# A change to a kernel

A Trainium2 kernel in raw Bass for eight cores. Each change is traced through the code before it is run; then its result is given, and at the end why.

## The inputs

From the reference program:

~~~python
kernel_name = 'mk_seq_postln_d1_jaxref_1024_aa1f2e'
def setup_inputs(seed: int = 0):
    np.random.seed(seed)
    _w = jnp.asarray
    def _L0_attn_setup():
        import jax, jax.numpy as jnp
        import numpy as np
        B, T, D = (8, 2048, 1024)
        K_SIZE = 1024
        key = jax.random.key(seed)
        ks = jax.random.split(key, 4)
        s = 0.02
        return {'minibatch': jax.random.normal(ks[0], (B, T, D), dtype=jnp.float32), 'Wq': jax.random.normal(ks[1], (D, K_SIZE), dtype=jnp.float32) * s, 'bq': jnp.zeros((K_SIZE,), dtype=jnp.float32), 'Wk': jax.random.normal(ks[2], (D, K_SIZE), dtype=jnp.float32) * s, 'bk': jnp.zeros((K_SIZE,), dtype=jnp.float32), 'Wv': jax.random.normal(ks[3], (D, D), dtype=jnp.float32) * s, 'bv': jnp.zeros((D,), dtype=jnp.float32)}
    _L0_attn_in = _L0_attn_setup()
    def _L0_ffn_setup():
        import jax, jax.numpy as jnp
        import numpy as np
        D_MODEL = 1024
        M = 64
        INNER = 16
        key = jax.random.key(seed)
        ks = jax.random.split(key, 9)
        def init(k, shape, fan_in):
            bound = 1.0 / np.sqrt(fan_in)
            return jax.random.uniform(k, shape, jnp.float32, -bound, bound)
        x = jax.random.normal(ks[0], (16, 4096, D_MODEL), dtype=jnp.float32)
        Win = init(ks[1], (D_MODEL, M), D_MODEL)
        bin_ = init(ks[2], (M,), D_MODEL)
        W1 = init(ks[3], (M, INNER), 1)
        b1 = init(ks[4], (M, INNER), 1)
        W2 = init(ks[5], (M, INNER), INNER)
        b2 = init(ks[6], (M,), INNER)
        Wout = init(ks[7], (M, D_MODEL), M)
        bout = init(ks[8], (D_MODEL,), M)
        return {'x': x, 'Win': Win, 'bin_': bin_, 'W1': W1, 'b1': b1, 'W2': W2, 'b2': b2, 'Wout': Wout, 'bout': bout}
    _L0_ffn_in = _L0_ffn_setup()
    _d = {
        "L0_attn_minibatch": _L0_attn_in["minibatch"],
        "L0_attn_Wq": _L0_attn_in["Wq"],
        "L0_attn_bq": _L0_attn_in["bq"],
        "L0_attn_Wk": _L0_attn_in["Wk"],
        "L0_attn_bk": _L0_attn_in["bk"],
        "L0_attn_Wv": _L0_attn_in["Wv"],
        "L0_attn_bv": _L0_attn_in["bv"],
        "L0_ffn_Win": _L0_ffn_in["Win"],
        "L0_ffn_bin_": _L0_ffn_in["bin_"],
        "L0_ffn_W1": _L0_ffn_in["W1"],
        "L0_ffn_b1": _L0_ffn_in["b1"],
        "L0_ffn_W2": _L0_ffn_in["W2"],
        "L0_ffn_b2": _L0_ffn_in["b2"],
        "L0_ffn_Wout": _L0_ffn_in["Wout"],
        "L0_ffn_bout": _L0_ffn_in["bout"],
    }
    _x0 = _d["L0_attn_minibatch"]
    _d["L0_attn_minibatch"] = jax.random.normal(jax.random.fold_in(jax.random.key(seed), 1), (8, 2048, 1024), dtype=_x0.dtype)
    del _x0
    return _d
~~~

## The kernel

This version passes the check below.

~~~python
import numpy as np
import concourse.bass as bass
import concourse.mybir as mybir
from concourse.bass_utils import run_bass_kernel_spmd
from contextlib import ExitStack
F32 = mybir.dt.float32
BF16 = mybir.dt.bfloat16
AF = mybir.ActivationFunctionType
ALU = mybir.AluOpType
AX = mybir.AxisListType
T, D = 2048, 1024
NT, NDC = 16, 8
M, INNER = 64, 16
NXS = 8
VS = D + M
CW = [T - 128 * jc for jc in range(NT)]
COFF = [sum(CW[:jc]) for jc in range(NT)]
PTOT = sum(CW)
NCH = [2 if w > 1024 else 1 for w in CW]
CH0 = [sum(NCH[:jc]) for jc in range(NT)]
LATE = 12
NRA = 5
BANK6, BANK7 = 6 * 512, 7 * 512
def chunk(jc, c):
    return COFF[jc] + 1024 * c, min(1024, CW[jc] - 1024 * c)
def big_slots():
    slot, n = {}, 0
    for s in range(LATE):
        for c in range(NCH[s]):
            slot["s", s, c] = n % 3
            n += 1
        slot["k", 4 + s] = n % 3
        n += 1
        if s >= 1:
            slot["r", s - 1] = n % 3
            n += 1
        if s >= 3:
            slot["o", s - 3] = n % 3
            n += 1
    slot["o", 9] = 2
    for s in range(LATE, NT + 1):
        if s < NT:
            slot["s", s, 0] = 2
        slot["r", s - 1] = s % 2
        slot["o", s - 2] = 2
    slot["o", 15] = 1
    return slot
SLOT = big_slots()
BASE = [0, 1024, 2048]
def build_nc(debug=False):
    nc = bass.Bass("TRN2", target_bir_lowering=False)
    def din(name, shape):
        return nc.dram_tensor(name, shape, F32, kind="ExternalInput").ap()
    x_h = din("x", [T, D])
    xt_h = din("xt", [D, T])
    wqT_h = din("wqT", [D, D])
    wkT_h = din("wkT", [D, D])
    wv_h = din("wv", [D, D])
    wvT_h = din("wvT", [D, D])
    bq_h = din("bqT", [128, 8])
    bk_h = din("bkT", [128, 8])
    bv_h = din("bvT", [128, 8])
    bvb_h = din("bvb", [128, D])
    win_h = din("win", [D, M])
    bin_h = din("bin2", [128, 1])
    w1c_h = din("w1c", [128, 8])
    b1c_h = din("b1c", [128, 8])
    w2d_h = din("w2d", [128, 8 * M])
    b2c_h = din("b2c", [M, 1])
    wout_h = din("wout", [M, D])
    boutr_h = din("boutr", [1, D])
    mask_h = din("mask", [128, 128])
    ident_h = din("ident", [128, 128])
    z_h = nc.dram_tensor("z", [T, D], F32, kind="ExternalOutput").ap()
    left, right, sems = ExitStack(), ExitStack(), ExitStack()
    def sbl(name, shape, dtype):
        return left.enter_context(nc.sbuf_tensor(name + "_sb", shape, dtype, side="left"))
    def sem(name):
        return sems.enter_context(nc.semaphore(name))
    ps = left.enter_context(nc.psum_tensor("ps", [128, 4096], F32))
    xT = sbl("xT", [128, NDC * T], BF16)
    Kp = sbl("Kp", [128, NDC * T], BF16)
    V = sbl("V", [128, NT * VS], BF16)
    P = sbl("P", [128, PTOT], BF16)
    B = sbl("B", [128, NDC * D], BF16)
    bvb = sbl("bvb", [128, D], BF16)
    mask = sbl("mask", [128, 128], BF16)
    ident = sbl("ident", [128, 128], BF16)
    onesm = sbl("onesm", [128, 128], BF16)
    winc = sbl("winc", [128, NDC * M], BF16)
    winc2 = sbl("winc2", [128, NDC * M], BF16)
    WU = sbl("WU", [128, NDC * 65], BF16)
    w2d = sbl("w2d", [128, 8 * M], BF16)
    wout = sbl("wout", [M + 1, D], BF16)
    w1c = sbl("w1c", [128, 8], F32)
    b1c = sbl("b1c", [128, 8], F32)
    b1x = sbl("b1x", [128, 8], F32)
    bin2 = sbl("bin2", [128, 1], F32)
    b2c = sbl("b2c", [M, 1], F32)
    b2x = sbl("b2x", [M, 1], F32)
    nb1 = sbl("nb1", [128, 8], F32)
    b1h = sbl("b1h", [128, 8], BF16)
    bq = sbl("bq", [128, 8], BF16)
    bk = sbl("bk", [128, 8], BF16)
    bv = sbl("bv", [128, 8], BF16)
    bvw = sbl("bvw", [128, M], F32)
    w_s = sbl("w_s", [128, 8], F32)
    qk_s = sbl("qk_s", [128, 1], F32)
    c_s = sbl("c_s", [128, 16], F32)
    eps = sbl("eps", [128, 1], F32)
    nm0 = sbl("nm0", [128, 16], F32)
    nm1 = sbl("nm1", [128, 16], F32)
    nmr = sbl("nmr", [128, 16], F32)
    eb = sbl("eb", [128, 32], F32)
    S_s = sbl("S_s", [128, 32], F32)
    f0 = sbl("f0", [128, 16], F32)
    St = sbl("St", [128, 16], F32)
    R1 = sbl("R1", [128, 16], F32)
    R0 = sbl("R0", [128, 16], F32)
    ysum = sbl("ysum", [128, 32], F32)
    nmean = sbl("nmean", [128, 32], F32)
    ssq = sbl("ssq", [128, 32], F32)
    lnv = sbl("lnv", [128, 32], F32)
    rstd = sbl("rstd", [128, 32], F32)
    sb2 = sbl("sb2", [128, 2 * 128], BF16)
    gTs = sbl("gTs", [M + 1, 2 * 128], BF16)
    r1 = ExitStack()
    wv = r1.enter_context(nc.sbuf_tensor("wv_sb", [128, NDC * D], BF16, side="right"))
    wkT = r1.enter_context(nc.sbuf_tensor("wkT_sb", [128, NDC * D], BF16, side="right"))
    wqT = r1.enter_context(nc.sbuf_tensor("wqT_sb", [128, NDC * D], BF16, side="right"))
    wvf = Kp[:, :].bitcast(F32)
    x0f = P[:, 0:8192].bitcast(F32)
    wvT = P[:, 8192:16384]
    bvrep = P[:, 16384:17408]
    bkrep = Kp[:, 0:D]
    winf = B[:, 0:2 * NDC * M].bitcast(F32)
    sWv = [sem(f"sWv{k}") for k in range(8)]
    sX0 = [sem(f"sX0_{k}") for k in range(8)]
    sX1 = [sem(f"sX1_{k}") for k in range(4)]
    sX2, sX3, sWk, sWq, sBv, sWvT = sem("sX2"), sem("sX3"), sem("sWk"), sem("sWq"), sem("sBv"), sem("sWvT")
    sCst, sFfn, sFb, sWin, sZst = sem("sCst"), sem("sFfn"), sem("sFb"), sem("sWin"), sem("sZst")
    sXs = [sem(f"sXs{k}") for k in range(NXS)]
    pV, pCs, pB, pW, pU, pK, pVw = (sem("pV"), sem("pCs"), sem("pB"), sem("pW"), sem("pU"),
                                    sem("pK"), sem("pVw"))
    pS, pSp, pR, pT, pG, pO = sem("pS"), sem("pSp"), sem("pR"), sem("pT"), sem("pG"), sem("pO")
    vX0, vV, vRep, vWc, vWu, vU, vVw, vSet, vOne = (
        sem("vX0"), sem("vV"), sem("vRep"), sem("vWc"), sem("vWu"), sem("vU"), sem("vVw"),
        sem("vSet"), sem("vOne"))
    vB1, vH, pB2 = sem("vB1"), sem("vH"), sem("pB2")
    vMax, vMin, vEb, vSum, vRc, vR0, vSc = (sem("vMax"), sem("vMin"), sem("vEb"), sem("vSum"),
                                            sem("vRc"), sem("vR0"), sem("vSc"))
    vY, vNm, vS, vG, vZp, vNm2, vZ = (sem("vY"), sem("vNm"), sem("vS"), sem("vG"), sem("vZp"),
                                      sem("vNm2"), sem("vZ"))
    aWv, aB, aK, aEx, aF0, aSq, aLn, aRs, aH, aSq2, aLn2, aRs2 = (
        sem("aWv"), sem("aB"), sem("aK"), sem("aEx"), sem("aF0"), sem("aSq"), sem("aLn"),
        sem("aRs"), sem("aH"), sem("aSq2"), sem("aLn2"), sem("aRs2"))
    emptied = {}
    def pair(k):
        return ps[:, k * 1024:(k + 1) * 1024]
    csum = ps[:, BANK6:BANK6 + 64]
    bvwp = ps[:, BANK6 + 64:BANK6 + 128]
    wp, up, qkp = BANK6 + 128, BANK6 + 136, BANK6 + 144
    VWP = (2 * 1024, 2 * 1024 + 512, BANK6 + 256)
    VWT = ((0, 7), (7, 7), (14, 2))
    with nc.Block() as block:
        xT3 = xT[:, :].rearrange("p (c t) -> p c t", c=NDC)
        xt3 = xt_h.rearrange("(c p) t -> p c t", p=128)
        V3 = V[:, :].rearrange("p (t v) -> p t v", t=NT)
        WU3 = WU[:, :].rearrange("p (c m) -> p c m", c=NDC)
        @block.gpsimd
        def _(g):
            g.wait_ge(sX0[5], 16)
            g.dma_start(out=bvb[:, :], in_=bvb_h).then_inc(sBv, 16)
            for k in range(4):
                g.dma_start(out=xT3[:, 2 * k:2 * k + 2, 512:1024],
                            in_=xt3[:, 2 * k:2 * k + 2, 512:1024]).then_inc(sX1[k], 16)
            g.dma_start(out=xT3[:, :, 1024:1536], in_=xt3[:, :, 1024:1536]).then_inc(sX2, 16)
            g.dma_start(out=xT3[:, :, 1536:2048], in_=xt3[:, :, 1536:2048]).then_inc(sX3, 16)
            g.dma_start(out=bq[:, :], in_=bq_h).then_inc(sCst, 16)
            g.dma_start(out=bk[:, :], in_=bk_h).then_inc(sCst, 16)
            g.dma_start(out=bv[:, :], in_=bv_h).then_inc(sCst, 16)
            g.dma_start(out=wkT[:, :].rearrange("p (c o) -> p c o", c=NDC),
                        in_=wkT_h.rearrange("(c p) o -> p c o", p=128)).then_inc(sWk, 16)
            g.dma_start(out=wqT[:, :].rearrange("p (c o) -> p c o", c=NDC),
                        in_=wqT_h.rearrange("(c p) o -> p c o", p=128)).then_inc(sWq, 16)
            g.dma_start(out=wvT.rearrange("p (c o) -> p c o", c=NDC),
                        in_=wvT_h.rearrange("(c p) o -> p c o", p=128)).then_inc(sWvT, 16)
            g.dma_start(out=mask[:, :], in_=mask_h).then_inc(sFfn, 16)
            g.dma_start(out=ident[:, :], in_=ident_h).then_inc(sFfn, 16)
            g.dma_start(out=w2d[:, :], in_=w2d_h).then_inc(sFfn, 16)
            g.dma_start(out=wout[0:M, :], in_=wout_h).then_inc(sFfn, 16)
            g.dma_start(out=wout[M:M + 1, :], in_=boutr_h).then_inc(sFfn, 16)
        @block.tensor
        def _(t):
            def vmm(tt, vt, kc, k):
                return t.matmul(ps[:, k * 1024 + vt * 512:k * 1024 + vt * 512 + 512],
                                xT[:, kc * T + tt * 128:kc * T + tt * 128 + 128],
                                wv[:, kc * D + vt * 512:kc * D + vt * 512 + 512],
                                start=(kc == 0), stop=(kc == 7))
            for kc in range(6):
                t.wait_ge(vX0, kc + 1)
                t.wait_ge(aWv, kc + 1)
                for tt in range(4):
                    for vt in range(2):
                        vmm(tt, vt, kc, tt)
            t.wait_ge(vX0, 8)
            t.wait_ge(aWv, 8)
            for tt in range(4):
                for vt in range(2):
                    for kc in (6, 7):
                        ins = vmm(tt, vt, kc, tt)
                ins.then_inc(pV, 1)
            for h in range(2):
                for kc in range(NDC):
                    if h == 0 and kc % 2 == 0:
                        t.wait_ge(sX1[kc // 2], 16)
                    for tt in (4 + 2 * h, 5 + 2 * h):
                        if kc == 0:
                            t.wait_ge(vV, tt - 4 + 1)
                        for vt in range(2):
                            ins = vmm(tt, vt, kc, tt - 4)
                        if kc == 7:
                            ins.then_inc(pV, 1)
            for tt in range(8, 16):
                if tt == 8:
                    t.wait_ge(sX2, 16)
                if tt == 12:
                    t.wait_ge(sX3, 16)
                k = (tt - 8) % 3
                t.wait_ge(vV, 4 + k + 1 if tt < 11 else tt - 3 + 1)
                for vt in range(2):
                    for kc in range(NDC):
                        ins = vmm(tt, vt, kc, k)
                ins.then_inc(pV, 1)
                if tt == 9:
                    t.wait_ge(vV, 8)
                    t.wait_ge(vOne, 2)
                    t.wait_ge(sWin, 16)
                    for kc in range(NDC):
                        ins = t.matmul(csum, onesm[:, :], winc2[:, kc * M:(kc + 1) * M],
                                       start=(kc == 0), stop=(kc == 7))
                    ins.then_inc(pCs, 1)
            t.wait_ge(sWk, 16)
            t.wait_ge(sWq, 16)
            t.wait_ge(sCst, 48)
            t.wait_ge(vWc, 1)
            for dc in range(NDC):
                k = (8 + dc) % 3
                if dc < 3:
                    t.wait_ge(vV, 14 + dc)
                else:
                    t.wait_ge(aB, dc - 2)
                for h in range(2):
                    for kc in range(NDC):
                        o = k * 1024 + h * 512
                        ins = t.matmul(ps[:, o:o + 512],
                                       wkT[:, kc * D + dc * 128:kc * D + dc * 128 + 128],
                                       wqT[:, kc * D + h * 512:kc * D + h * 512 + 512],
                                       start=(kc == 0), stop=(kc == 7))
                ins.then_inc(pB, 1)
                for kc in range(NDC):
                    t.matmul(ps[:, wp + dc:wp + dc + 1],
                             wqT[:, kc * D + dc * 128:kc * D + dc * 128 + 128],
                             bk[:, kc:kc + 1], start=(kc == 0), stop=(kc == 7))
                for kc in range(NDC):
                    t.matmul(ps[:, up + dc:up + dc + 1],
                             wkT[:, kc * D + dc * 128:kc * D + dc * 128 + 128],
                             bq[:, kc:kc + 1], start=(kc == 0), stop=(kc == 7))
            t.wait_ge(vRep, 2)
            for kc in range(NDC):
                t.matmul(ps[:, qkp:qkp + 1], bkrep[:, kc * 128:(kc + 1) * 128],
                         bq[:, kc:kc + 1], start=(kc == 0), stop=(kc == 7))
            t.wait_ge(vWc, 2)
            for kc in range(NDC):
                ins = t.matmul(bvwp, bvrep[:, kc * 128:(kc + 1) * 128],
                               winc[:, kc * M:(kc + 1) * M], start=(kc == 0), stop=(kc == 7))
            ins.then_inc(pW, 1)
            t.wait_ge(sWvT, 16)
            for dc in range(NDC):
                for kc in range(NDC):
                    ins = t.matmul(ps[:, BANK7 + dc * M:BANK7 + (dc + 1) * M],
                                   wvT[:, kc * D + dc * 128:kc * D + dc * 128 + 128],
                                   winc[:, kc * M:(kc + 1) * M], start=(kc == 0), stop=(kc == 7))
            ins.then_inc(pU, 1)
            for u in range(4):
                k = (1, 2, 0, 1)[u]
                if u == 0:
                    t.wait_ge(aB, 8)
                if u == 3:
                    t.wait_ge(aK, 2)
                for h in range(2):
                    oc = 2 * u + h
                    for kc in range(NDC):
                        ins = t.matmul(ps[:, k * 1024 + h * 512:k * 1024 + h * 512 + 512],
                                       B[:, kc * D + oc * 128:kc * D + oc * 128 + 128],
                                       xT[:, kc * T:kc * T + 512],
                                       start=(kc == 0), stop=(kc == 7))
                ins.then_inc(pK, 1)
            t.wait_ge(vU, 2)
            t.wait_ge(aK, 4)
            t.wait_ge(vWu, 4)
            for n in range(3):
                t0, nt = VWT[n]
                for tt in range(t0, t0 + nt):
                    o = VWP[n] + (tt - t0) * 65
                    for kc in range(NDC):
                        ins = t.matmul(ps[:, o:o + 65],
                                       xT[:, kc * T + tt * 128:kc * T + tt * 128 + 128],
                                       WU[:, kc * 65:kc * 65 + 65],
                                       start=(kc == 0), stop=(kc == 7))
                ins.then_inc(pVw, 1)
        emptied[0] = (aK, 6)
        emptied[1] = (aK, 8)
        emptied[2] = (vVw, 4)
        @block.vector
        def _(v):
            v.memset(onesm[:, :], -1.0 / D).then_inc(vOne, 1)
            v.memset(eps[:, :], 1e-5).then_inc(vSet, 1)
            v.memset(gTs[M:M + 1, :], 1.0).then_inc(vSet, 1)
            for kc in range(NDC):
                v.wait_ge(sX0[kc], 16)
                v.tensor_copy(xT3[:, kc, 0:512], x0f[:, kc * 512:(kc + 1) * 512]).then_inc(vX0, 1)
            v.wait_ge(sBv, 16)
            def vevac(tt, k):
                v.wait_ge(pV, tt + 1)
                v.tensor_tensor(V3[:, tt, 0:D], pair(k), bvb[:, :], ALU.add).then_inc(vV, 1)
            for tt in range(4):
                vevac(tt, tt)
            v.wait_ge(sWin, 16)
            v.tensor_copy(winc2[:, :], winf).then_inc(vOne, 1)
            for tt in range(4, 8):
                vevac(tt, tt - 4)
            for tt in range(8, 16):
                vevac(tt, (tt - 8) % 3)
                if tt == 10:
                    v.wait_ge(pCs, 1)
                    v.tensor_tensor(winc[:, :].rearrange("p (c m) -> p c m", c=NDC),
                                    winf.rearrange("p (c m) -> p c m", c=NDC),
                                    csum.unsqueeze(1).to_broadcast([128, NDC, M]),
                                    ALU.add).then_inc(vWc, 1)
                    v.wait_ge(vWc, 1)
                    v.tensor_scalar(winc2[:, :], winc[:, :], 2.0, None, ALU.mult).then_inc(vWc, 1)
            v.wait_ge(sFb, 64)
            v.scalar_tensor_tensor(b1x[:, :], w1c[:, :], bin2[:, 0:1], b1c[:, :],
                                   ALU.mult, ALU.add).then_inc(vB1, 1)
            v.wait_ge(vB1, 1)
            v.tensor_scalar(nb1[:, :], b1x[:, :], -1.0, None, ALU.mult).then_inc(vB1, 1)
            v.tensor_copy(b1h[:, :], b1x[:, :]).then_inc(vB1, 1)
            v.wait_ge(sCst, 48)
            v.tensor_copy(bkrep.rearrange("p (c m) -> p c m", c=NDC),
                          bk[:, :].unsqueeze(2).to_broadcast([128, NDC, 128])).then_inc(vRep, 1)
            v.tensor_copy(bvrep.rearrange("p (c m) -> p c m", c=NDC),
                          bv[:, :].unsqueeze(2).to_broadcast([128, NDC, 128])).then_inc(vRep, 1)
            v.wait_ge(pW, 1)
            v.tensor_copy(w_s[:, :], ps[:, wp:wp + 8]).then_inc(vWu, 1)
            v.tensor_copy(WU3[:, :, 64:65], ps[:, up:up + 8].unsqueeze(2)).then_inc(vWu, 1)
            v.tensor_copy(qk_s[:, :], ps[:, qkp:qkp + 1]).then_inc(vWu, 1)
            v.tensor_copy(bvw[:, :], bvwp).then_inc(vWu, 1)
            v.wait_ge(pU, 1)
            v.tensor_copy(WU3[:, :, 0:M],
                          ps[:, BANK7:BANK7 + 512].rearrange("p (c m) -> p c m", c=NDC)
                          ).then_inc(vU, 2)
            v.wait_ge(vWu, 4)
            for n in range(3):
                t0, nt = VWT[n]
                src = ps[:, VWP[n]:VWP[n] + nt * 65].rearrange("p (t m) -> p t m", t=nt)
                v.wait_ge(pVw, n + 1)
                v.tensor_scalar(c_s[:, t0:t0 + nt].unsqueeze(2), src[:, :, 64:65], qk_s[:, 0:1],
                                None, ALU.add).then_inc(vVw, 1)
                v.tensor_tensor(V3[:, t0:t0 + nt, D:VS], src[:, :, 0:M],
                                bvw[:, :].unsqueeze(1).to_broadcast([128, nt, M]),
                                ALU.add).then_inc(vVw, 1)
        def k_evac(a, n, k):
            nt, u = n // 4, n % 4
            a.wait_ge(pK, n + 1)
            for h in range(2):
                oc = 2 * u + h
                a.activation(Kp[:, oc * T + nt * 512:oc * T + nt * 512 + 512],
                             ps[:, k * 1024 + h * 512:k * 1024 + h * 512 + 512],
                             AF.Identity, bias=w_s[:, oc:oc + 1], scale=1.0).then_inc(aK, 1)
        @block.scalar
        def _(a):
            for kc in range(NDC):
                a.wait_ge(sWv[kc], 16)
                a.activation(wv[:, kc * D:(kc + 1) * D], wvf[:, kc * D:(kc + 1) * D],
                             AF.Identity).then_inc(aWv, 1)
            for dc in range(NDC):
                a.wait_ge(pB, dc + 1)
                a.activation(B[:, dc * D:(dc + 1) * D], pair((8 + dc) % 3),
                             AF.Identity).then_inc(aB, 1)
            a.wait_ge(vWu, 1)
            for u in range(4):
                k_evac(a, u, (1, 2, 0, 1)[u])
        @block.sync
        def _(s):
            for kc in range(NDC):
                s.dma_start(out=wvf[:, kc * D:(kc + 1) * D],
                            in_=wv_h[kc * 128:(kc + 1) * 128, :]).then_inc(sWv[kc], 16)
                s.dma_start(out=x0f[:, kc * 512:(kc + 1) * 512],
                            in_=xt_h[kc * 128:(kc + 1) * 128, 0:512]).then_inc(sX0[kc], 16)
            s.dma_start(out=winf.rearrange("p (c m) -> p c m", c=NDC),
                        in_=win_h.rearrange("(c p) m -> p c m", p=128)).then_inc(sWin, 16)
            s.dma_start(out=w1c[:, :], in_=w1c_h).then_inc(sFb, 16)
            s.dma_start(out=b1c[:, :], in_=b1c_h).then_inc(sFb, 16)
            s.dma_start(out=bin2[:, :], in_=bin_h).then_inc(sFb, 16)
            s.dma_start(out=b2c[:, :], in_=b2c_h).then_inc(sFb, 16)
        r1.close()
        def sbr(name, shape, dtype):
            return right.enter_context(nc.sbuf_tensor(name + "_sb", shape, dtype, side="right"))
        xs = sbr("xs", [128, NXS * D], F32)
        HT = sbr("HT", [128, 2 * D], BF16)
        junk = sbr("junk", [128, D], BF16)
        def xsl(it):
            return xs[:, (it % NXS) * D:(it % NXS + 1) * D]
        sp_ps = ps[:, BANK6:BANK6 + M]
        st_ps = ps[:, BANK7:BANK7 + 128]
        s2_ps = ps[:, BANK6 + 128:BANK6 + 256]
        def sb_tok(it):
            return sb2[:, (it % 2) * 128:(it % 2 + 1) * 128]
        g_ps = ps[0:M, BANK7 + 128:BANK7 + 256]
        @block.tensor
        def _(t):
            def into(k, done):
                t.wait_ge(*emptied[k])
                emptied[k] = done
            def score(jc, c):
                off, w = chunk(jc, c)
                i0 = jc * 128 + 1024 * c
                k = SLOT["s", jc, c]
                into(k, (aEx, CH0[jc] + c + 1))
                if c == 0 and jc % 4 == 0:
                    t.wait_ge(aK, 2 * jc + 8)
                for s0 in range(0, w, 512):
                    sw = min(512, w - s0)
                    diag = c == 0 and s0 == 0
                    for kc in range(NDC):
                        ins = t.matmul(ps[:, BASE[k] + s0:BASE[k] + s0 + sw],
                                       Kp[:, kc * T + jc * 128:kc * T + jc * 128 + 128],
                                       xT[:, kc * T + i0 + s0:kc * T + i0 + s0 + sw],
                                       start=(kc == 0), stop=(kc == 7 and not diag))
                    if diag:
                        ins = t.matmul(ps[:, BASE[k]:BASE[k] + 128], ident[:, :], mask[:, :],
                                       start=False, stop=True)
                ins.then_inc(pS, 1)
            def kprime(n):
                nt, u = n // 4, n % 4
                k = SLOT["k", n]
                into(k, (aK, 2 * n + 2))
                for h in range(2):
                    oc = 2 * u + h
                    for kc in range(NDC):
                        ins = t.matmul(ps[:, k * 1024 + h * 512:k * 1024 + h * 512 + 512],
                                       B[:, kc * D + oc * 128:kc * D + oc * 128 + 128],
                                       xT[:, kc * T + nt * 512:kc * T + nt * 512 + 512],
                                       start=(kc == 0), stop=(kc == 7))
                ins.then_inc(pK, 1)
            def read_s(it):
                if it == 0:
                    t.wait_ge(vVw, 6)
                else:
                    t.wait_ge(vS, it)
                for kc in range(NDC):
                    t.matmul(sp_ps, xT[:, kc * T + it * 128:kc * T + it * 128 + 128],
                             winc2[:, kc * M:(kc + 1) * M], start=(kc == 0), stop=False)
                for jc in range(it + 1):
                    o = COFF[jc] + (it - jc) * 128
                    ins = t.matmul(sp_ps, P[:, o:o + 128], V[:, jc * VS + D:(jc + 1) * VS],
                                   start=False, stop=(jc == it))
                ins.then_inc(pSp, 1)
            def read_v(it, vt, lo, hi):
                k = SLOT["r", it]
                if vt == 0 and lo == 0:
                    into(k, (vY, it + 1))
                for jc in range(lo, hi):
                    if vt == 0 and jc == it:
                        t.wait_ge(vSc, CH0[it] + NCH[it])
                    o = COFF[jc] + (it - jc) * 128
                    ins = t.matmul(ps[:, k * 1024 + vt * 512:k * 1024 + vt * 512 + 512],
                                   P[:, o:o + 128],
                                   V[:, jc * VS + vt * 512:jc * VS + vt * 512 + 512],
                                   start=(jc == 0), stop=(jc == it))
                if vt == 1 and hi == it + 1:
                    ins.then_inc(pR, 1)
            def ffn_t(it):
                t.wait_ge(vS, it + 1)
                if it == 0:
                    t.wait_ge(vB1, 4)
                t.matmul(s2_ps, sb_tok(it), ident[:, :], start=True, stop=True)
                t.matmul(st_ps, sb_tok(it), ident[:, :], start=True, stop=True).then_inc(pT, 1)
            def ffn_g(it):
                t.wait_ge(aH, NRA * (it + 1))
                t.wait_ge(vH, (8 - NRA) * (it + 1))
                for k in range(8):
                    ins = t.matmul(g_ps, w2d[:, k * M:(k + 1) * M],
                                   HT[:, (it % 2) * D + k * 128:(it % 2) * D + (k + 1) * 128],
                                   start=(k == 0), stop=(k == 7))
                ins.then_inc(pG, 1)
            def ffn_o(it):
                k = SLOT["o", it]
                t.wait_ge(vG, it + 1)
                into(k, (vZp, it + 1))
                for vt in range(2):
                    ins = t.matmul(ps[:, k * 1024 + vt * 512:k * 1024 + vt * 512 + 512],
                                   gTs[:, (it % 2) * 128:(it % 2 + 1) * 128],
                                   wout[:, vt * 512:(vt + 1) * 512], start=True, stop=True)
                ins.then_inc(pO, 1)
            t.wait_ge(sFfn, 16 * 5)
            t.wait_ge(vSet, 2)
            t.wait_ge(vB1, 3)
            for k in range(NRA, 8):
                ins = t.matmul(ps[0:M, BANK7:BANK7 + 1], w2d[:, k * M:(k + 1) * M], b1h[:, k:k + 1],
                               start=(k == NRA), stop=(k == 7))
            ins.then_inc(pB2, 1)
            for s in range(LATE):
                for c in range(NCH[s]):
                    score(s, c)
                kprime(4 + s)
                if s == LATE - 1:
                    ffn_g(s - 3)
                if s >= 1:
                    read_v(s - 1, 0, 0, s)
                if s == LATE - 1:
                    ffn_o(s - 3)
                    ffn_t(s - 2)
                elif s >= 3:
                    ffn_g(s - 3)
                if s >= 1:
                    read_v(s - 1, 1, 0, s)
                if s == LATE - 1:
                    ffn_g(s - 2)
                if s >= 1:
                    read_s(s - 1)
                if s == LATE - 1:
                    ffn_o(s - 2)
                else:
                    if s >= 3:
                        ffn_o(s - 3)
                    if s >= 2:
                        ffn_t(s - 2)
            for s in range(LATE, NT + 1):
                read_v(s - 1, 0, 0, s)
                if s < NT:
                    score(s, 0)
                ffn_t(s - 2)
                read_v(s - 1, 1, 0, s)
                ffn_g(s - 2)
                read_s(s - 1)
                ffn_o(s - 2)
            ffn_t(15)
            ffn_g(15)
            ffn_o(15)
        @block.vector
        def _(v):
            def smax(jc, c):
                off, w = chunk(jc, c)
                n = CH0[jc] + c
                b = BASE[SLOT["s", jc, c]]
                v.wait_ge(pS, n + 1)
                dst = (nm0, nm1)[c]
                v.tensor_reduce(dst[:, jc:jc + 1], ps[:, b:b + w],
                                AX.X, ALU.max, negate=True).then_inc(vMax, 1)
                if c == 1:
                    v.wait_ge(vMax, n + 1)
                    v.tensor_tensor(nmr[:, jc:jc + 1], nm0[:, jc:jc + 1], nm1[:, jc:jc + 1],
                                    ALU.min).then_inc(vMin, 1)
                    v.wait_ge(vMin, jc + 1)
                    src = nmr
                else:
                    v.wait_ge(vMax, n + 1)
                    src = nm0
                if jc == 0 and c == 0:
                    v.wait_ge(vVw, 6)
                v.scalar_tensor_tensor(eb[:, 2 * jc + c:2 * jc + c + 1], src[:, jc:jc + 1],
                                       c_s[:, jc:jc + 1], c_s[:, jc:jc + 1],
                                       ALU.subtract, ALU.add).then_inc(vEb, 1)
            def scale(jc):
                if NCH[jc] == 2:
                    v.wait_ge(aF0, jc + 1)
                    v.wait_ge(aEx, CH0[jc] + 2)
                    v.scalar_tensor_tensor(St[:, jc:jc + 1], S_s[:, 2 * jc:2 * jc + 1],
                                           f0[:, jc:jc + 1], S_s[:, 2 * jc + 1:2 * jc + 2],
                                           ALU.mult, ALU.add).then_inc(vSum, 1)
                    v.wait_ge(vSum, jc + 1)
                    v.reciprocal(R1[:, jc:jc + 1], St[:, jc:jc + 1]).then_inc(vRc, 1)
                    v.wait_ge(vRc, jc + 1)
                    v.tensor_tensor(R0[:, jc:jc + 1], R1[:, jc:jc + 1], f0[:, jc:jc + 1],
                                    ALU.mult).then_inc(vR0, 1)
                    off, w = chunk(jc, 1)
                    v.tensor_scalar(P[:, off:off + w], P[:, off:off + w], R1[:, jc:jc + 1],
                                    1.0 / 32.0, ALU.mult, ALU.mult).then_inc(vSc, 1)
                    v.wait_ge(vR0, jc + 1)
                    off, w = chunk(jc, 0)
                    v.tensor_scalar(P[:, off:off + w], P[:, off:off + w], R0[:, jc:jc + 1],
                                    1.0 / 32.0, ALU.mult, ALU.mult).then_inc(vSc, 1)
                else:
                    v.wait_ge(aEx, CH0[jc] + 1)
                    v.reciprocal(R1[:, jc:jc + 1], S_s[:, 2 * jc:2 * jc + 1]).then_inc(vRc, 1)
                    v.wait_ge(vRc, jc + 1)
                    off, w = chunk(jc, 0)
                    v.tensor_scalar(P[:, off:off + w], P[:, off:off + w], R1[:, jc:jc + 1],
                                    1.0 / 32.0, ALU.mult, ALU.mult).then_inc(vSc, 1)
            def resid(it):
                v.wait_ge(sXs[it % NXS], 16 * (it // NXS + 1))
                v.wait_ge(pR, it + 1)
                v.scalar_tensor_tensor(xsl(it), xsl(it), 2.0, pair(SLOT["r", it]),
                                       ALU.mult, ALU.add,
                                       accum_out=ysum[:, it:it + 1]).then_inc(vY, 1)
                v.wait_ge(vY, it + 1)
                v.tensor_scalar(nmean[:, it:it + 1], ysum[:, it:it + 1], -1.0 / D, None,
                                ALU.mult).then_inc(vNm, 1)
            def sev(it):
                v.wait_ge(aRs, it + 1)
                v.wait_ge(pSp, it + 1)
                if it >= 2:
                    v.wait_ge(pT, it - 1)
                v.tensor_scalar(sb_tok(it).rearrange("p (h m) -> p h m", h=2),
                                sp_ps.unsqueeze(1).to_broadcast([128, 2, M]),
                                rstd[:, it:it + 1], None, ALU.mult).then_inc(vS, 1)
            def gev(it):
                v.wait_ge(pG, it + 1)
                if it >= 2:
                    v.wait_ge(pO, it - 1)
                v.tensor_scalar(gTs[0:M, (it % 2) * 128:(it % 2) * 128 + 128], g_ps,
                                b2x[:, 0:1], None, ALU.add).then_inc(vG, 1)
            def vrelu(it):
                v.wait_ge(pT, it + 1)
                if it >= 2:
                    v.wait_ge(pG, it - 1)
                for k in range(NRA, 8):
                    v.tensor_scalar(HT[:, (it % 2) * D + k * 128:(it % 2) * D + (k + 1) * 128],
                                    s2_ps, w1c[:, k:k + 1], nb1[:, k:k + 1],
                                    ALU.mult, ALU.max).then_inc(vH, 1)
            def zpre(it):
                v.wait_ge(pO, it + 1)
                v.scalar_tensor_tensor(xsl(it), xsl(it), rstd[:, it:it + 1],
                                       pair(SLOT["o", it]), ALU.mult, ALU.add,
                                       accum_out=ysum[:, 16 + it:17 + it]).then_inc(vZp, 1)
                v.wait_ge(vZp, it + 1)
                v.tensor_scalar(nmean[:, 16 + it:17 + it], ysum[:, 16 + it:17 + it], -1.0 / D,
                                None, ALU.mult).then_inc(vNm2, 1)
            def norm2(it):
                v.wait_ge(aRs2, it + 1)
                v.tensor_scalar(xsl(it), xsl(it), nmean[:, 16 + it:17 + it],
                                rstd[:, 16 + it:17 + it], ALU.add, ALU.mult).then_inc(vZ, 1)
            v.wait_ge(pB2, 1)
            v.tensor_tensor(b2x[:, :], b2c[:, :], ps[0:M, BANK7:BANK7 + 1],
                            ALU.add).then_inc(vB1, 1)
            v.wait_ge(vB1, 4)
            for s in range(LATE):
                if s >= 3:
                    vrelu(s - 3)
                if s >= 2:
                    resid(s - 2)
                if s >= 4:
                    zpre(s - 4)
                smax(s, 0)
                if s >= 2:
                    sev(s - 2)
                if NCH[s] == 2:
                    smax(s, 1)
                if s == LATE - 1:
                    gev(s - 3)
                if s >= 4:
                    norm2(s - 4)
                scale(s)
                if s == LATE - 1:
                    vrelu(s - 2)
                    zpre(s - 3)
                    gev(s - 2)
                elif s >= 3:
                    gev(s - 3)
            for s in range(LATE, NT + 1):
                resid(s - 2)
                zpre(s - 3)
                sev(s - 2)
                vrelu(s - 2)
                if s < NT:
                    smax(s, 0)
                norm2(s - 4)
                if s < NT:
                    scale(s)
                gev(s - 2)
            resid(15)
            zpre(14)
            sev(15)
            vrelu(15)
            norm2(13)
            gev(15)
            zpre(15)
            norm2(14)
            norm2(15)
        @block.scalar
        def _(a):
            def sexp(jc, c):
                off, w = chunk(jc, c)
                n = CH0[jc] + c
                b = BASE[SLOT["s", jc, c]]
                a.wait_ge(vEb, n + 1)
                a.activation(P[:, off:off + w], ps[:, b:b + w], AF.Exp,
                             bias=eb[:, 2 * jc + c:2 * jc + c + 1], scale=1.0,
                             accum_out=S_s[:, 2 * jc + c:2 * jc + c + 1]).then_inc(aEx, 1)
                if c == 1:
                    a.activation(f0[:, jc:jc + 1], nm0[:, jc:jc + 1], AF.Exp,
                                 bias=nmr[:, jc:jc + 1], scale=-1.0).then_inc(aF0, 1)
            def stat1(it):
                a.wait_ge(vNm, it + 1)
                if it >= 1:
                    a.wait_ge(aSq, it)
                a.activation(junk[:, :], xsl(it), AF.Square, bias=nmean[:, it:it + 1],
                             scale=1.0, accum_out=ssq[:, it:it + 1]).then_inc(aSq, 1)
                a.wait_ge(aSq, it + 1)
                a.activation(lnv[:, it:it + 1], ssq[:, it:it + 1], AF.Ln,
                             bias=eps[:, 0:1], scale=1.0 / D).then_inc(aLn, 1)
                a.wait_ge(aLn, it + 1)
                a.activation(rstd[:, it:it + 1], lnv[:, it:it + 1], AF.Exp,
                             scale=-0.5).then_inc(aRs, 1)
            def stat2(it):
                a.wait_ge(vNm2, it + 1)
                if it >= 1:
                    a.wait_ge(aSq2, it)
                a.activation(junk[:, :], xsl(it), AF.Square, bias=nmean[:, 16 + it:17 + it],
                             scale=1.0, accum_out=ssq[:, 16 + it:17 + it]).then_inc(aSq2, 1)
                a.wait_ge(aSq2, it + 1)
                a.activation(lnv[:, 16 + it:17 + it], ssq[:, 16 + it:17 + it], AF.Ln,
                             bias=eps[:, 0:1], scale=1.0 / D).then_inc(aLn2, 1)
                a.wait_ge(aLn2, it + 1)
                a.activation(rstd[:, 16 + it:17 + it], lnv[:, 16 + it:17 + it], AF.Exp,
                             scale=-0.5).then_inc(aRs2, 1)
            def relu(it):
                a.wait_ge(pT, it + 1)
                if it >= 2:
                    a.wait_ge(pG, it - 1)
                for k in range(NRA):
                    a.activation(HT[:, (it % 2) * D + k * 128:(it % 2) * D + (k + 1) * 128],
                                 st_ps, AF.Relu, bias=b1x[:, k:k + 1],
                                 scale=w1c[:, k:k + 1]).then_inc(aH, 1)
            a.wait_ge(vSet, 1)
            a.wait_ge(vB1, 4)
            for s in range(LATE):
                if s >= 3:
                    relu(s - 3)
                if s >= 2:
                    stat1(s - 2)
                sexp(s, 0)
                if s >= 4:
                    stat2(s - 4)
                if NCH[s] == 2:
                    sexp(s, 1)
                k_evac(a, 4 + s, SLOT["k", 4 + s])
                if s == LATE - 1:
                    relu(s - 2)
                    stat2(s - 3)
            for s in range(LATE, NT):
                stat1(s - 2)
                relu(s - 2)
                sexp(s, 0)
                stat2(s - 3)
            stat1(14)
            relu(14)
            stat2(13)
            stat1(15)
            relu(15)
            stat2(14)
            stat2(15)
        @block.sync
        def _(s):
            s.wait_ge(pU, 1)
            for it in range(NXS):
                s.dma_start(out=xsl(it), in_=x_h[it * 128:(it + 1) * 128, :]
                            ).then_inc(sXs[it], 16)
            for it in range(NT):
                s.wait_ge(vZ, it + 1)
                s.dma_start(out=z_h[it * 128:(it + 1) * 128, :], in_=xsl(it)).then_inc(sZst, 16)
                if it + NXS < NT:
                    s.wait_ge(sZst, 16 * (it + 1))
                    s.dma_start(out=xsl(it + NXS),
                                in_=x_h[(it + NXS) * 128:(it + NXS + 1) * 128, :]
                                ).then_inc(sXs[it % NXS], 16)
            s.wait_ge(sZst, 16 * NT)
    right.close()
    left.close()
    sems.close()
    return nc
def _host_layout(inputs):
    f32 = np.float32
    def get(name):
        return np.asarray(inputs[name], dtype=f32)
    def by_half(a):
        return a.reshape(M, 8, 2).transpose(2, 0, 1).reshape(128, 8)
    w2d = np.zeros((2, M, 8, M), dtype=f32)
    rows = np.arange(M)
    w2 = by_half(get("L0_ffn_W2")).reshape(2, M, 8)
    for hh in range(2):
        w2d[hh, rows, :, rows] = w2[hh]
    at = np.arange(128)
    d = {
        "wqT": get("L0_attn_Wq").T,
        "wkT": get("L0_attn_Wk").T,
        "wv": get("L0_attn_Wv"),
        "wvT": get("L0_attn_Wv").T,
        "bqT": get("L0_attn_bq").reshape(8, 128).T,
        "bkT": get("L0_attn_bk").reshape(8, 128).T,
        "bvT": get("L0_attn_bv").reshape(8, 128).T,
        "bvb": np.broadcast_to(get("L0_attn_bv")[None, :], (128, D)),
        "win": get("L0_ffn_Win"),
        "bin2": np.tile(get("L0_ffn_bin_").reshape(M, 1), (2, 1)),
        "w1c": by_half(get("L0_ffn_W1")),
        "b1c": by_half(get("L0_ffn_b1")),
        "w2d": w2d.reshape(128, 8 * M),
        "b2c": get("L0_ffn_b2").reshape(M, 1),
        "wout": get("L0_ffn_Wout"),
        "boutr": get("L0_ffn_bout").reshape(1, D),
        "mask": np.where(at[None, :] >= at[:, None], f32(0.0), f32(-1e30)),
        "ident": np.eye(128, dtype=f32),
    }
    return {k: np.ascontiguousarray(a) for k, a in d.items()}
def kernel(**inputs):
    xfull = np.ascontiguousarray(np.asarray(inputs["L0_attn_minibatch"], dtype=np.float32))
    shared = _host_layout(inputs)
    nc = build_nc()
    in_maps = []
    for b in range(8):
        m = dict(shared)
        m["x"] = np.ascontiguousarray(xfull[b])
        m["xt"] = np.ascontiguousarray(xfull[b].T)
        in_maps.append(m)
    res = run_bass_kernel_spmd(nc, in_maps, core_ids=list(range(8)))
    return np.stack([np.asarray(r["z"], dtype=np.float32) for r in res.results], axis=0)
~~~

## The check

Each version is built for the chip and then run in the instruction-level simulator with its race detector on. The run must end, and the outputs must be finite and agree with the reference within bounds. A version can fail by a data race, a semaphore race, a deadlock, NaN or inf, wrong values, a read of memory that it has not written, or a refusal by the build. The simulator fills memory that was never written with NaN and refuses most reads of bytes that still belong to an earlier tile.

## Change 1, to the kernel above

~~~diff
--- before.py
+++ after.py
@@ -154,6 +154,8 @@
     aWv, aB, aK, aEx, aF0, aSq, aLn, aRs, aH, aSq2, aLn2, aRs2 = (
         sem("aWv"), sem("aB"), sem("aK"), sem("aEx"), sem("aF0"), sem("aSq"), sem("aLn"),
         sem("aRs"), sem("aH"), sem("aSq2"), sem("aLn2"), sem("aRs2"))
+    pRh, pOh, vBn, vMv = sem("pRh"), sem("pOh"), sem("vBn"), sem("vMv")
+    vRh, vZh = sem("vRh"), sem("vZh")
     emptied = {}
     def pair(k):
         return ps[:, k * 1024:(k + 1) * 1024]
@@ -410,6 +412,8 @@
         xs = sbr("xs", [128, NXS * D], F32)
         HT = sbr("HT", [128, 2 * D], BF16)
         junk = sbr("junk", [128, D], BF16)
+        bst = sbr("bst", [128, 2, 12], F32)
+        mv = sbr("mv", [128, 2, 2], F32)
         def xsl(it):
             return xs[:, (it % NXS) * D:(it % NXS + 1) * D]
         sp_ps = ps[:, BANK6:BANK6 + M]
@@ -418,6 +422,7 @@
         def sb_tok(it):
             return sb2[:, (it % 2) * 128:(it % 2 + 1) * 128]
         g_ps = ps[0:M, BANK7 + 128:BANK7 + 256]
+        g15_ps = ps[0:M, BASE[SLOT["r", 15]]:BASE[SLOT["r", 15]] + 128]
         @block.tensor
         def _(t):
             def into(k, done):
@@ -481,6 +486,8 @@
                                    start=(jc == 0), stop=(jc == it))
                 if vt == 1 and hi == it + 1:
                     ins.then_inc(pR, 1)
+                if it == 15 and vt == 0:
+                    ins.then_inc(pRh, 1)
             def ffn_t(it):
                 t.wait_ge(vS, it + 1)
                 if it == 0:
@@ -503,7 +510,19 @@
                     ins = t.matmul(ps[:, k * 1024 + vt * 512:k * 1024 + vt * 512 + 512],
                                    gTs[:, (it % 2) * 128:(it % 2 + 1) * 128],
                                    wout[:, vt * 512:(vt + 1) * 512], start=True, stop=True)
+                    if it == 15 and vt == 0:
+                        ins.then_inc(pOh, 1)
                 ins.then_inc(pO, 1)
+            def ffn_g_last(it):
+                for n, k in enumerate((0, 5, 1, 6, 2, 7, 3, 4)):
+                    if k < NRA:
+                        t.wait_ge(aH, NRA * it + k + 1)
+                    else:
+                        t.wait_ge(vH, (8 - NRA) * it + k - NRA + 1)
+                    ins = t.matmul(g15_ps, w2d[:, k * M:(k + 1) * M],
+                                   HT[:, (it % 2) * D + k * 128:(it % 2) * D + (k + 1) * 128],
+                                   start=(n == 0), stop=(n == 7))
+                ins.then_inc(pG, 1)
             t.wait_ge(sFfn, 16 * 5)
             t.wait_ge(vSet, 2)
             t.wait_ge(vB1, 3)
@@ -547,7 +566,7 @@
                 read_s(s - 1)
                 ffn_o(s - 2)
             ffn_t(15)
-            ffn_g(15)
+            ffn_g_last(15)
             ffn_o(15)
         @block.vector
         def _(v):
@@ -620,7 +639,8 @@
                 v.wait_ge(pG, it + 1)
                 if it >= 2:
                     v.wait_ge(pO, it - 1)
-                v.tensor_scalar(gTs[0:M, (it % 2) * 128:(it % 2) * 128 + 128], g_ps,
+                v.tensor_scalar(gTs[0:M, (it % 2) * 128:(it % 2) * 128 + 128],
+                                g15_ps if it == 15 else g_ps,
                                 b2x[:, 0:1], None, ALU.add).then_inc(vG, 1)
             def vrelu(it):
                 v.wait_ge(pT, it + 1)
@@ -638,6 +658,36 @@
                 v.wait_ge(vZp, it + 1)
                 v.tensor_scalar(nmean[:, 16 + it:17 + it], ysum[:, 16 + it:17 + it], -1.0 / D,
                                 None, ALU.mult).then_inc(vNm2, 1)
+            def half(a, h):
+                return a[:, h * 512:(h + 1) * 512]
+            def resid_half(it, h):
+                if h == 0:
+                    v.wait_ge(sXs[it % NXS], 16 * (it // NXS + 1))
+                    v.wait_ge(pRh, 1)
+                else:
+                    v.wait_ge(pR, it + 1)
+                v.scalar_tensor_tensor(half(xsl(it), h), half(xsl(it), h), 2.0,
+                                       half(pair(SLOT["r", it]), h),
+                                       ALU.mult, ALU.add).then_inc(vRh, 1)
+                v.wait_ge(vRh, h + 1)
+                v.bn_stats(bst[:, 0, 6 * h:6 * h + 6], half(xsl(it), h)).then_inc(vBn, 1)
+            def zpre_half(it, h):
+                if h == 0:
+                    v.wait_ge(pOh, 1)
+                else:
+                    v.wait_ge(pO, it + 1)
+                v.scalar_tensor_tensor(half(xsl(it), h), half(xsl(it), h), rstd[:, it:it + 1],
+                                       half(pair(SLOT["o", it]), h), ALU.mult, ALU.add
+                                       ).then_inc(vZh, 1)
+                v.wait_ge(vZh, h + 1)
+                v.bn_stats(bst[:, 1, 6 * h:6 * h + 6], half(xsl(it), h)).then_inc(vBn, 1)
+            def moments(n):
+                v.wait_ge(vBn, 2 * n + 2)
+                v.bn_aggr(mv[:, n, :], bst[:, n, :]).then_inc(vMv, 1)
+            def norm2_half(it, h):
+                v.wait_ge(aRs2, it + 1)
+                v.tensor_scalar(half(xsl(it), h), half(xsl(it), h), mv[:, 1, 0:1],
+                                rstd[:, 16 + it:17 + it], ALU.subtract, ALU.mult).then_inc(vZ, 1)
             def norm2(it):
                 v.wait_ge(aRs2, it + 1)
                 v.tensor_scalar(xsl(it), xsl(it), nmean[:, 16 + it:17 + it],
@@ -679,16 +729,22 @@
                 norm2(s - 4)
                 if s < NT:
                     scale(s)
-                gev(s - 2)
-            resid(15)
-            zpre(14)
+                    gev(s - 2)
+            resid_half(15, 0)
+            resid_half(15, 1)
+            moments(0)
+            gev(14)
             sev(15)
             vrelu(15)
+            zpre(14)
+            gev(15)
             norm2(13)
-            gev(15)
-            zpre(15)
+            zpre_half(15, 0)
+            zpre_half(15, 1)
+            moments(1)
             norm2(14)
-            norm2(15)
+            norm2_half(15, 0)
+            norm2_half(15, 1)
         @block.scalar
         def _(a):
             def sexp(jc, c):
@@ -726,6 +782,14 @@
                 a.wait_ge(aLn2, it + 1)
                 a.activation(rstd[:, 16 + it:17 + it], lnv[:, 16 + it:17 + it], AF.Exp,
                              scale=-0.5).then_inc(aRs2, 1)
+            def root(it, n, sLn, sRs):
+                a.wait_ge(vMv, n + 1)
+                a.activation(lnv[:, 16 * n + it:16 * n + it + 1], mv[:, n, 1:2], AF.Ln,
+                             bias=eps[:, 0:1], scale=1.0).then_inc(sLn, 1)
+                a.wait_ge(sLn, it + 1)
+                a.activation(rstd[:, 16 * n + it:16 * n + it + 1],
+                             lnv[:, 16 * n + it:16 * n + it + 1], AF.Exp,
+                             scale=-0.5).then_inc(sRs, 1)
             def relu(it):
                 a.wait_ge(pT, it + 1)
                 if it >= 2:
@@ -758,10 +822,10 @@
             stat1(14)
             relu(14)
             stat2(13)
-            stat1(15)
+            root(15, 0, aLn, aRs)
             relu(15)
             stat2(14)
-            stat2(15)
+            root(15, 1, aLn2, aRs2)
         @block.sync
         def _(s):
             s.wait_ge(pU, 1)
@@ -769,6 +833,12 @@
                 s.dma_start(out=xsl(it), in_=x_h[it * 128:(it + 1) * 128, :]
                             ).then_inc(sXs[it], 16)
             for it in range(NT):
+                if it == NT - 1:
+                    for h in range(2):
+                        s.wait_ge(vZ, it + h + 1)
+                        s.dma_start(out=z_h[it * 128:(it + 1) * 128, h * 512:(h + 1) * 512],
+                                    in_=xsl(it)[:, h * 512:(h + 1) * 512]).then_inc(sZst, 16)
+                    break
                 s.wait_ge(vZ, it + 1)
                 s.dma_start(out=z_h[it * 128:(it + 1) * 128, :], in_=xsl(it)).then_inc(sZst, 16)
                 if it + NXS < NT:
@@ -776,7 +846,7 @@
                     s.dma_start(out=xsl(it + NXS),
                                 in_=x_h[(it + NXS) * 128:(it + NXS + 1) * 128, :]
                                 ).then_inc(sXs[it % NXS], 16)
-            s.wait_ge(sZst, 16 * NT)
+            s.wait_ge(sZst, 16 * (NT + 1))
     right.close()
     left.close()
     sems.close()
~~~

### Trace

1. Hunks in order.
- Six new semaphores: `pRh, pOh, vBn, vMv, vRh, vZh`.
- New SBUF tensors `bst` [128,2,12] and `mv` [128,2,2], F32, on the right side.
- `g15_ps`: partitions 0:64, 128 columns at `BASE[SLOT["r", 15]]`.
- `read_v` raises `pRh` for token tile 15, vt 0.
- `ffn_o(15)` raises `pOh` after vt 0.
- `ffn_g_last` replaces `ffn_g(15)`: k in the order 0,5,1,6,2,7,3,4, output `g15_ps`.
- `gev(15)` reads `g15_ps`.
- New vector helpers: `resid_half`, `zpre_half`, `moments`, `norm2_half`.
- Vector loop: `gev(s - 2)` moves under `if s < NT`, and the tail is reordered.
- Scalar: `root` replaces `stat1(15)` and `stat2(15)`.
- Sync: tile 15 is stored in two halves, final wait 16*17.

2. Resources. Existing semaphores add up to 90: 39 on the DMA side, 7+6 for the p groups, 9+3+7+7 for the v groups and 12 for the a group. With six more there are 96, under the 256 of the Trainium skill's overview. The right side after `r1.close()` holds 32768+4096+2048 bytes, and now 112 more, against 49152 for the three weights it replaces. Peak space does not grow. The new bytes lie over `wqT`, whose last readers are the early matmuls that precede `pU` on PE. The vector engine waits on `pU` long before it writes `bst`. This closes.

3. Slots. In `big_slots`, s=16 gives `slot["r", 15] = 0` and `slot["o", 14] = 2`; s=15 gives r14 = 1, s15 = 2, o13 = 2; the last line gives o15 = 1. So `g15_ps` is columns 0:128 of bank 0, r15 uses banks 0 and 1, and o15 uses banks 2 and 3.

4. Does `g15_ps` overwrite r15 before the residual has read it? The readers are the two `resid_half` operations. Each raises `vRh`, which the vector engine waits for before `bn_stats`. `moments(0)` waits `vBn` 2, `root(15,0)` waits `vMv` 1 and raises `aRs` to 16, `sev(15)` waits `aRs` 16 and raises `vS` to 16, and `ffn_t(15)` waits `vS` 16 ahead of `ffn_g_last` on PE. The chain is complete. `start=True` at n=0 clears bank 0 only, where both r15 groups of interest have ended.

5. Removed `vY` increment. `resid` now runs for 0..14, so `vY` stops at 15. Does anything wait for 16? `into(0, (vY, 16))` is recorded by `read_v(15, 0, ...)`, but no later `into(0, ...)` exists: `ffn_o(14)` takes slot 2 and `ffn_o(15)` slot 1. `emptied[1]` is `(vY, 15)` from r14, which is reached. For slot 2, `emptied[2]` is `(vZp, 14)`, met by `zpre(13)` in the s=16 trip. Closed by those values. `vNm` 16 was awaited only by the removed `stat1(15)`, and likewise `vNm2` 16 by `stat2(15)`.

6. Does the reordered tail deadlock? The vector s=16 trip ends with `vrelu(14)` and `norm2(12)`, without `gev(14)`.
- `resid_half(15,0)` needs `pRh` 1, raised by `read_v(15,0)`, which waits `vY` 14 and `vSc` for tile 15. Both are done.
- `resid_half(15,1)` needs `pR` 16; PE first runs `ffn_t(14)`, which needs `vS` 15 from `sev(14)`, already issued.
- `gev(14)` needs `pG` 15: `ffn_g(14)` waits `aH` 75 and `vH` 45, given by `relu(14)` and `vrelu(14)`.
- `sev(15)` needs `pSp` 16 and `aRs` 16. `read_s(15)` precedes `ffn_o(14)` on PE and waits only `vS` 15. Scalar reaches `root(15,0)` after `stat2(13)`, whose `vNm2` 14 comes from `zpre(13)`.
- `vrelu(15)` needs `pT` 16: PE must pass `ffn_o(14)`, which needs `vG` 15, now given by `gev(14)` ahead of it.
- `zpre(14)` needs `pO` 15, raised by that same `ffn_o(14)`.
- `gev(15)` needs `pG` 16, from `relu(15)` and `vrelu(15)`. `norm2(13)` needs `aRs2` 14.
- `zpre_half` needs `pOh` 1 and `pO` 16; `norm2(14)` needs `stat2(14)`, which needs `vNm2` 15 from `zpre(14)`; the last halves need `aRs2` 16.
Every wait is met by work already ahead of it.

7. `ffn_g_last` counts. Scalar waits are 75+k+1 for k=0..4, so 76..80; vector waits are 45+(k-5)+1, so 46..48. `relu(15)` and `vrelu(15)` raise one per k in that order, and their HT half is tile 15's. Does PE now write a bank under read? Scalar still reads `st_ps` in bank 7 and the vector engine reads `s2_ps` in bank 6, while PE writes bank 0. The Trainium skill's PSUM page makes the conflict one of bank and quadrant, so three separate banks are clean. The original `g_ps` would have shared bank 7, which explains the move.

8. Other bank overlaps. `resid_half(15,0)` reads bank 0 while PE fills bank 1 with vt 1. `zpre_half(15,0)` reads bank 2 while PE writes bank 3. `gev(14)` reads bank 7, and the next bank 7 write is `ffn_t(15)`, behind `ffn_o(14)`'s wait on `vG` 15. `gev(15)` reads bank 0 after `pG` 16 and no later matmul writes there. `read_s(15)` into bank 6 follows `ffn_g(14)`, which already waited for `vrelu(14)`.

9. Same-engine data. The Trainium skill's VectorE page says queue order does not make a read-after-write safe. `bn_stats` waits `vRh` h+1; `moments` waits `vBn` 2, then 4. `norm2_half` reads `mv[:, 1, 0:1]` without its own `vMv` wait, but `aRs2` 16 follows scalar's wait on `vMv` 2. In `root`, `sLn` is awaited at 16: 15 `stat1` or `stat2` increments and one of its own. `zpre_half` overwrites x after `moments(0)` saw both `bn_stats` complete, and `rstd[:, 15]` was waited in `sev(15)`.

10. Values. `bn_stats` covers 512 elements per half, six words each; `bst[:, n, :]` hands both groups to `bn_aggr`, giving mean and variance. `root` takes `Ln` of variance plus eps with scale 1.0, then `Exp` of -0.5 times it, the same quantity as ssq/D. The first LN's mean is not needed, since `zpre` never subtracted it and the second LN removes a constant per token. `norm2_half` subtracts the positive mean, where `norm2` adds the negative. Is the flat 12-word operand accepted by `bn_aggr`? The Trainium skill does not say; the words are contiguous and each write fills its own six, so all twelve are written. A small risk stays.

11. Stores. `vZ` reaches 14 at `norm2(13)`, 15 at `norm2(14)`, 16 and 17 at the halves. Sync waits 16 then 17 for tile 15 and breaks. `sZst` totals 15+2 DMAs, 272, equal to `16 * (NT + 1)`. The `xs` reload waits, for tiles 0..7, are unchanged.

12. Weighing. No unordered access, unmet wait or wrong index was found. The riskiest new access is PE's write of `g15_ps` over r15, closed by the `vS` 16 wait in `ffn_t(15)`. What remains is the form of the `bn_aggr` operand. The forecast is a pass.

Verdict before the run: it passes the check (chance of passing: 88 in 100).

### Result

The version passed the check. It also gave the right result on a Trainium2 chip.

## Why change 1 passed

A near version failed with a data race:

~~~text
PsumBankConflict: PSUM bank conflict (core 0): PE WRITE(ps) and the earlier Activation READ(ps) both use PSUM bank 7, partitions 0-31, and nothing orders them: the earlier instruction is Activation instruction #249 and engine PE is only synchronized with Activation instructions through #245.
Prior Instruction I-3524 : ACT Activation out=[dt.bfloat16@HT_sb_set+1536:[[2048, 128], [1, 128]]] in=[dt.float32@ps_set+3584:[[4096, 128], [1, 128]], dt.float32@b1x_sb_set+4:[[8, 128], [1, 1]], dt.float32@w1c_sb_set+4:[[8, 128], [1, 1]], 0] func=ActivationFunctionType.Relu  update:S[aH]++1
[cut]
~~~

From that version to this one:

~~~diff
--- before.py
+++ after.py
@@ -423,4 +423,5 @@
             return sb2[:, (it % 2) * 128:(it % 2 + 1) * 128]
         g_ps = ps[0:M, BANK7 + 128:BANK7 + 256]
+        g15_ps = ps[0:M, BASE[SLOT["r", 15]]:BASE[SLOT["r", 15]] + 128]
         @block.tensor
         def _(t):
@@ -519,5 +520,5 @@
                     else:
                         t.wait_ge(vH, (8 - NRA) * it + k - NRA + 1)
-                    ins = t.matmul(g_ps, w2d[:, k * M:(k + 1) * M],
+                    ins = t.matmul(g15_ps, w2d[:, k * M:(k + 1) * M],
                                    HT[:, (it % 2) * D + k * 128:(it % 2) * D + (k + 1) * 128],
                                    start=(n == 0), stop=(n == 7))
@@ -639,5 +640,6 @@
                 if it >= 2:
                     v.wait_ge(pO, it - 1)
-                v.tensor_scalar(gTs[0:M, (it % 2) * 128:(it % 2) * 128 + 128], g_ps,
+                v.tensor_scalar(gTs[0:M, (it % 2) * 128:(it % 2) * 128 + 128],
+                                g15_ps if it == 15 else g_ps,
                                 b2x[:, 0:1], None, ALU.add).then_inc(vG, 1)
             def vrelu(it):
~~~

The riskiest spot is `ffn_g_last(15)`. It waits per slice, `t.wait_ge(aH, NRA * it + k + 1)`, so its first matmul (k=0) may issue at `aH` 76 while `relu(15)` still has four activations reading `st_ps` in bank 7. The old `ffn_g` waited for all of them, `aH` 80 for tile 15, before writing `g_ps` in the same bank.

The near version kept the per-slice waits but wrote `g_ps`. Its message names that pair: a PE write to bank 7, partitions 0-31, against a Relu activation reading `ps_set+3584` (`BANK7`) with `b1x_sb_set+4`, that is k=4, the last of the five activations: the offsets count elements, and `HT_sb_set+1536` is 1024 + 4 * 128, in the upper `HT` half of an odd tile. PE was synchronized through #245, the activation was #249. The PSUM page's rule is that two engines on one bank and quadrant must be ordered, whatever the address.

The passing version writes `g15_ps`. `SLOT["r", 15]` is set in the trip s=16 to `s % 2` = 0, and `BASE[0]` is 0, so bank 0. Its earlier readers, `resid_half(15, 0)` on bank 0, finish before `sev(15)`: `vRh`, `vBn` 2, `vMv` 1, `aRs` 16, then `vS` 16, which `ffn_t(15)` awaits. `gev(15)` reads bank 0 only after `pG` 16.

The trace in hindsight. Steps 4 and 7 decided it: step 4 orders the bank 0 write behind both residual reads, step 7 sees that `g_ps` would have shared bank 7 with the readers.

Step 2's counts stand: the printed lists hold 8+8+4+6+5+8 = 39 on the DMA side, then 7+6, 9, 3, 7, 7 and 12, which is 90. Step 9's "15 `stat1` or `stat2` increments and one of its own" gives 16, also right. Step 5's `vY` 15 and step 11's 272 recount correctly. One clause of step 4 is wrong, without effect on its conclusion: bank 0 does not hold both r15 groups, only that of vt 0; the group of vt 1 is in bank 1, as steps 3 and 8 say. 

Step 10 left the flat 12-word `bn_aggr` operand open; the result settles it for simulator and chip.

When a wait for all readers is split into per-slice waits, check that the first write no longer lands in a PSUM bank and quadrant that later slices are still being read from; if it does, two cures are to keep the wait for all readers ahead of the first write, or to move the output to a bank or quadrant whose earlier accesses, reads and writes, are already ordered.
